# A change to a kernel

A Trainium2 kernel in raw Bass. Each change is traced through the code before it is run; then its result is given, and at the end why.

## The inputs

From the reference program:

~~~python
kernel_name = 'mk_adj_resnorm_d2_adj_256_1ca573'
~~~

The reference program's inputs, by name, type and shape:

~~~text
x: float32 [8, 2048, 256]
adj: float32 [8, 2048, 2048]
L0_gnn_weight: float32 [256, 256]
L0_gnn_bias: float32 [256]
L1_gnn_epsilon: float32 []
L1_gnn_W1: float32 [256, 1024]
L1_gnn_b1: float32 [1024]
L1_gnn_rms_weight: float32 [1024]
L1_gnn_W2: float32 [1024, 256]
L1_gnn_b2: float32 [256]
~~~

## The kernel

This version passes the check below. Parts that the changes do not touch are left out, as marked.

~~~python
from contextlib import ExitStack
import concourse.bass as bass
from concourse import mybir
F32 = mybir.dt.float32
F32R = mybir.dt.float32r
ALU = mybir.AluOpType
ACT = mybir.ActivationFunctionType
P = 128
QUADS = 4
QP = P // QUADS
LN_EPS = 1e-5
DEG_EPS = 1e-5
# ... lines 13 to 15 left out
def build(nc, x, adj, w0, bias0, eps, w1, b1, rms_w, w2, b2, y):
    B, N, D = x.shape
    H = w1.shape[1]
    NT = N // P
    CH = 512
    NJ = N // CH
    TPC = CH // P
    DK = D // P
    HK = H // P
    QW = N // QUADS
    UT = 2
    UPC = NT // UT
    UNITS = 2 * NJ * UPC
    RING = 3
# ... lines 30 to 37 left out
    with ExitStack() as both:
# ... lines 39 to 44 left out
        at = keep("at", [P, NT, N])
# ... lines 46 to 50 left out
        agg_in = in_at("agg_in", [P, 2, 2, DK, CH], 14, F32R)
        x1_offset = nc.sbuf_base
        x1 = keep("x1", [P, 2 * TPC, D])
        x1_rows = nc.alloc_sbuf_tensor_at("x1_rows", [P, QUADS, CH], F32, offset=x1_offset)
        sum_rows = keep("sum_rows", [P, N])
        agg_offset = nc.sbuf_base
        agg = keep("agg", [P, 2, DK, CH], F32R)
        agg_rows = nc.alloc_sbuf_tensor_at("agg_rows", [P, QUADS, CH], F32, offset=agg_offset)
# ... lines 59 to 63 left out
        psum = [both.enter_context(nc.psum_tensor(f"bank{i}", [P, CH], F32)) for i in range(8)]
# ... lines 65 to 67 left out
POOL_UNITS = ((1, 3, 5, 7), (1, 3), (3,), (2, 5), (3, 7), (2, 6), (2, 6), (1, 3, 6))
DVE_SUMS = (13,)
PART_TILES = 8
LATE_TILES = 2
FOLD_AT = (7, 2)
DEG_AT = (7, 5)
PART_AT = {(5, 2): [0], (5, 4): [1], (5, 6): [2], (6, 0): [3], (6, 2): [4], (6, 4): [5], (6, 6): [6], (7, 0): [7]}
NODE_LOAD_AT = {(1, 4): [8], (1, 7): [9], (2, 3): [10], (2, 6): [11], (3, 2): [12], (3, 5): [13], (4, 1): [14], (4, 4): [15]}
NODE_SUM_AT = {(1, 7): [8], (2, 3): [9], (2, 6): [10], (3, 2): [11], (3, 5): [12], (4, 1): [13], (4, 4): [14], (4, 7): [15]}
T_AT = {(5, 2): [0], (5, 4): [1], (5, 6): [2], (6, 0): [3], (6, 2): [4], (6, 4): [5], (6, 6): [6], (7, 0): [7],
# ... lines 78 to 88 stand in the diff
        g[k] for k in ("B", "N", "D", "NT", "CH", "NJ", "TPC", "DK", "UT", "UPC", "UNITS", "RING"))
    adj_rows, adj_nodes, x_rows, x_pairs, agg_scratch, x1_scratch = (
        g[k] for k in ("adj_rows", "adj_nodes", "x_rows", "x_pairs", "agg_scratch", "x1_scratch"))
    ident, psum, at, w1s, w2s, x1, x1_rows, sum_rows, agg_raw, agg, agg_rows = (
        g[k] for k in ("ident", "psum", "at", "w1s", "w2s", "x1", "x1_rows", "sum_rows", "agg_raw", "agg", "agg_rows"))
# ... lines 94 to 96 left out
    CPB = 2 * NJ
    LU = NJ * UPC
    XS = 4
    X1S = 2 * TPC
    PAIRS = NT // UT
    with ExitStack() as ctx:
# ... lines 103 to 108 left out
        unit_hi = sb("unit_hi", [P, RING, UT * CH], F32R)
        unit_lo = sb("unit_lo", [P, RING, UT * CH], F32R)
        w0s = sb("w0s", [P, DK, 2, D], F32R)
        fold = sb("fold", [P, P])
        bias = sb("bias", [P, D])
        eps_sb = sb("eps_sb", [P, 1])
        third = sb("third", [P, QUADS, CH])
        x_in = third[:, 0:2, :].rearrange("p q (s d) -> p (q s) d", d=D)
        part = sb("part", [P, NT, QUADS])
        sums = sb("sums", [P, NT])
        deg = sb("deg", [P, NT])
        dinv = sb("dinv", [P, NT])
        minus_half = sb("minus_half", [P, NT])
# ... lines 122 to 124 left out
        mean_var = sb("mean_var", [P, TPC, 2])
        var_eps = sb("var_eps", [P, TPC])
        rstd = sb("rstd", [P, TPC])
# ... lines 128 to 133 stand in the diff
        feat_rows = [nc.alloc_sbuf_tensor_at(f"feat_rows{i}", [P, QUADS, CH], F32,
                                             offset=feat_offset + i * QUADS * CH * 4)[:, :, :] for i in range(4)]
        feat_x = nc.alloc_sbuf_tensor_at("feat_x", [P, NT, 2, D], F32, offset=feat_offset)
# ... lines 137 to 143 stand in the diff
        sum_rows_in = sem("sum_rows_in")
        x_loaded = [sem(f"x_loaded{s}") for s in range(XS)]
        x_pair_in = [sem(f"x_pair_in{p}") for p in range(PAIRS)]
# ... lines 147 to 150 left out
        act_summed = sem("act_summed")
        dve_summed = sem("dve_summed")
        node_summed = sem("node_summed")
        transposed = sem("transposed")
        sums_folded = sem("sums_folded")
        deg_ready = sem("deg_ready")
        dinv_ready = sem("dinv_ready")
        hi_ready = sem("hi_ready")
        dve_lo = sem("dve_lo")
        pool_lo = sem("pool_lo")
        unit_free = sem("unit_free")
        feat_hi = sem("feat_hi")
        feat_lo = sem("feat_lo")
        agg_hi = sem("agg_hi")
        agg_lo = sem("agg_lo")
# ... lines 166 to 171 left out
        var_ready = sem("var_ready")
        veps_ready = sem("veps_ready")
        rstd_ready = sem("rstd_ready")
        x1_ready = sem("x1_ready")
        x1_stored = [sem(f"x1_stored{h}") for h in range(2)]
        eps_added = sem("eps_added")
        block = ctx.enter_context(nc.Block())
# ... lines 179 to 185 stand in the diff
            return ring[:, (b * UNITS + c * UPC + u) % RING, :].rearrange("p (t n) -> p t n", t=UT)
        def pool_splits(c, u):
            return u in POOL_UNITS[c]
        def pool_units(n):
            return sum(pool_splits(v // UPC, v % UPC) for v in range(n))
        POOL_TOTAL = pool_units(UNITS)
        def wait_lo(eng, b, n):
            p = pool_units(n)
            if n - p:
                eng.wait_ge(dve_lo, b * (UNITS - POOL_TOTAL) + n - p)
            if p:
                eng.wait_ge(pool_lo, b * POOL_TOTAL + p)
        def place_of(k, first):
            return FIRST_PLACES[k] if first else LATER_PLACES[k]
        def rows_here(b, k, first):
            s = place_of(k, first)
            loads = (FIRST_PLACES if first else LATER_PLACES)[:k + 1].count(s)
            if not first:
                loads += FIRST_PLACES.count(s) + (b - 1) * LATER_PLACES.count(s)
            return rows_in[s], loads * 16 * QUADS
        def late_rows_here(b, k):
            s = place_of(k, False)
            assert s == place_of(k, True) and k == max(n for n in range(NT) if FIRST_PLACES[n] == s)
            assert k == max(n for n in range(NT) if LATER_PLACES[n] == s)
            return rows_in[s], (FIRST_PLACES.count(s) + b * LATER_PLACES.count(s)) * 16 * QUADS
        def x_here(b, t):
            return x_loaded[t % XS], (b * (NT // XS) + t // XS + 1) * 16 * QUADS
        def rows_view(k, first):
            return places[place_of(k, first)]
        ACT_TILES = NT - len(DVE_SUMS)
        def first_sums(k):
            d = sum(n <= k for n in DVE_SUMS)
            if k in DVE_SUMS:
                return dve_summed, d
# ... lines 220 to 226 stand in the diff
                return [u - 5]
            if c == 2 and u == 0:
                return [TPC - 1]
            if 2 <= c < NJ and u >= 4:
                return [TPC * (c - 1) + u - 4]
            return []
        def biased_at(c, u):
            if c == NJ:
                return [TPC * (c - 1) + i for i in {1: [0, 1], 2: [2, 3]}.get(u, [])]
            if c == 1 and u >= 4:
                return [u - 4]
# ... lines 238 to 250 stand in the diff
                return [NJ - 1]
            return []
        @block.sync
        def _(sp):
# ... lines 255 to 257 left out
            with nc.allow_non_contiguous_dma(reason="a hidden unit's bias and weight go to its partition"):
# ... lines 259 to 263 left out
            def load_rows(b, k, first, *waits):
                rows = [adj_rows[b, k, q] for q in range(QUADS)]
                wait_all(*waits)
                for q in range(QUADS):
                    sp.dma_start(rows_view(k, first)[QP * q:QP * (q + 1), :, :], rows[q])\
                        .then_inc(rows_in[place_of(k, first)], 16)
            def load_first(k):
                before = max((n for n in range(k) if place_of(n, True) == place_of(k, True)), default=None)
                if place_of(k, True) == SUM_PLACE and before is None:
                    load_rows(0, k, True, (w0_ready, 1))
                elif before is None:
                    load_rows(0, k, True)
                else:
                    load_rows(0, k, True, first_sums(before), (transposed, before + 1))
# ... lines 278 to 291 left out
            def load_nodes(b, t):
                rows = [adj_nodes[b + 1, t, q] for q in range(QUADS)]
# ... lines 294 to 297 left out
                for q in range(QUADS):
                    sp.dma_start(sum_rows[QP * q:QP * (q + 1), :], rows[q]).then_inc(sum_rows_in, 16)
            def load_x_pair(b, p, *waits):
                src = [x_pairs[b, q][:, UT * p:UT * (p + 1), :] for q in range(QUADS)]
                wait_all(*waits)
                for q in range(QUADS):
                    dst = feat_x[QP * q:QP * (q + 1), UT * p:UT * (p + 1), 1, :]
                    sp.dma_start(dst, src[q]).then_inc(x_pair_in[p], 16)
            def load_x(b, t):
                src = [x_rows[b, t, q] for q in range(QUADS)]
                if t < XS:
                    third_last = max(n for n in range(NT) if LATER_PLACES[n] == THIRD)
                    assert third_last == max(n for n in range(NT) if FIRST_PLACES[n] == THIRD)
                    wait_all((transposed, b * NT + third_last + 1), (act_summed, ACT_TILES))
                else:
                    wait_all((summed, b * NT + t - XS + 2))
                for q in range(QUADS):
                    sp.dma_start(x_in[QP * q:QP * (q + 1), t % XS, :], src[q]).then_inc(x_loaded[t % XS], 16)
            def store_x1(b, j):
                dst = x1_scratch[b * NJ + j]
# ... lines 318 to 341 stand in the diff
                        for k in ROWS_AT.get((c, u), []):
                            load_later(b, k)
                        for p in X_PAIR_AT.get((c, u), []):
                            load_x_pair(b + 1, p, (unit_free, b * UNITS + (CPB - 1) * UPC + p + 1 + RING))
                if is_last:
                    load_for_dense()
            def load_for_dense():
                sp.wait_ge(x1_stored[0], B * (NJ // 2) * 16)
                sp.wait_ge(x1_stored[1], B * (NJ // 2) * 16)
                sp.wait_ge(feat_lo, B * 2 * NT)
# ... lines 352 to 354 left out
                wait_lo(sp, last_batch, LU + (NJ - 1) * UPC + 3)
# ... lines 356 to 364 left out
        def _(act):
            def sum_first(k):
                if k in DVE_SUMS:
                    return
                act.wait_ge(*rows_here(0, k, True))
                _, count = first_sums(k)
# ... lines 371 to 377 stand in the diff
                act.wait_ge(*rows_here(b + 1, k, False))
                act.wait_ge(act_summed, ACT_TILES + b * PART_TILES + k)
                for q in range(QUADS):
                    last = act.activation(y_ps[q][:, :], rows_view(k, False)[:, q, :], ACT.Copy,
                                          accum_out=part[:, k, q:q + 1])
                last.then_inc(act_summed, 1)
            def sum_nodes(b, t):
                act.wait_ge(sum_rows_in, (b * NODE_TILES + t - PART_TILES + 1) * 16 * QUADS)
# ... lines 386 to 393 stand in the diff
            def split_x1(b, t):
                act.wait_ge(unit_free, b * UNITS + LU - UPC + t // UT + 1 + RING)
# ... lines 396 to 409 stand in the diff
                        act.wait_ge(agg_stored[p], (b * (NJ // 2) + 1) * 16)
                elif c <= NJ:
                    act.wait_ge(y_ready, b * NT + TPC * c)
                elif c > NJ + 1:
                    act.wait_ge(agg_stored[c % 2], (b * (NJ // 2) + (c - NJ) // 2 + 1) * 16)
                for ob in range(DK):
                    if c < NJ:
                        last = act.copy(agg[:, 0, ob, :], agg_ps[c % 2][ob][:, :])
                    else:
                        last = act.copy(agg_rows[:, DK * (c % 2) + ob, :], agg_ps[c % 2][ob][:, :])
                last.then_inc(agg_hi if c < NJ else agg_lo, 1)
            def store_agg(b, c):
                act.wait_ge(agg_lo, b * CPB + c + 3)
                act.dma_start(agg_scratch[b * NJ + (c - NJ)],
                              agg_rows[:, DK * (c % 2):DK * (c % 2 + 1), :].rearrange("p k n -> p (k n)"))\
                    .then_inc(agg_stored[c % 2], 16)
            for stored in agg_stored:
# ... lines 427 to 448 stand in the diff
                        for p in X1_FEAT_AT.get((c, u), []):
                            for t in range(UT * p, UT * (p + 1)):
                                split_x1(b, t)
                        split_unit(b, c, u)
                        if not is_last:
                            for p in X_FEAT_AT.get((c, u), []):
                                for t in range(UT * p, UT * (p + 1)):
# ... lines 456 to 462 stand in the diff
                            wait_lo(act, b, LU + (NJ - 1) * UPC + 2)
                            act.copy(w1s[:, 0, :, :], w1_in).then_inc(w_hi, 1)
                            act.copy(w2s[:, :, 0, :], w2_in).then_inc(w_hi, 1)
                if is_last:
                    split_agg(b, CPB - 1)
                    store_agg(b, CPB - 1)
                    return
                for u in range(UPC):
                    if u == 2:
                        split_agg(b, CPB - 1)
                    if u == 3:
                        store_agg(b, CPB - 1)
                    unit(b + 1, CPB, u)
            over_batches(act, body)
        @block.gpsimd
        def _(pool):
            pool.memset(minus_half[:, :], -0.5)
            pool.memset(ln_eps[:, :], LN_EPS)
            pool.memset(fold[:, :], 0.0).then_inc(pool_consts, 1)
# ... lines 482 to 485 left out
            for n, s in enumerate(range(-(QUADS - 1), QUADS)):
                if n:
                    pool.wait_ge(pool_consts, 3 + n)
                pool.affine_select(out=fold[:, :], in_=fold[:, :], compare_op=ALU.not_equal, fill=1.0,
                                   base=-QP * s, pattern=[[-1, P]], channel_multiplier=1).then_inc(pool_consts, 1)
# ... lines 491 to 500 stand in the diff
                pool.tensor_tensor(x_in[:, t % XS, :], x_in[:, t % XS, :], bias[:, :], ALU.add).then_inc(biased, 1)
            def find_rstd(b, j):
                pool.wait_ge(var_ready, b * NJ + j + 1)
# ... lines 504 to 521 stand in the diff
                if not is_last:
                    for u in POOL_UNITS[0]:
                        split_unit(b + 1, 0, u)
            over_batches(pool, body)
        @block.vector
        def _(dve):
            dve.sem_inc(summed, 1)
            dve.sem_inc(agg_lo, 2)
            def transpose_rows(b, k, first):
                if k < NT - LATE_TILES:
# ... lines 532 to 537 stand in the diff
            def sum_first(k):
                if k not in DVE_SUMS:
                    return
                dve.wait_ge(*rows_here(0, k, True))
                dve.tensor_reduce(part[:, k, :], rows_view(k, True), axis=mybir.AxisListType.X, op=ALU.add)\
                    .then_inc(dve_summed, 1)
            def split_x(b, t):
                dve.wait_ge(feat_hi, b * 2 * NT + t + 1)
                dve.scalar_tensor_tensor(feat[:, t, 1, :], feat_x[:, t, 1, :], dinv[:, t:t + 1],
                                         feat[:, t, 0, :].bitcast(F32), op0=ALU.mult, op1=ALU.subtract)\
                    .then_inc(feat_lo, 1)
            def split_x1(b, t):
                dve.wait_ge(feat_hi, b * 2 * NT + NT + t + 1)
                dve.tensor_tensor(feat[:, t, 1, :], x1[:, t % X1S, :], feat[:, t, 0, :].bitcast(F32), ALU.subtract)\
                    .then_inc(feat_lo, 1)
            def split_unit(b, c, u):
# ... lines 554 to 563 stand in the diff
                    last = dve.tensor_scalar(deg[rows, 0:tiles], folded[rows, :, q], DEG_EPS, None, op0=ALU.add)
                if tiles < NT:
                    dve.wait_ge(node_summed, b * NODE_TILES)
                    last = dve.tensor_scalar(deg[:, tiles:NT], sums[:, tiles:NT], DEG_EPS, None, op0=ALU.add)
                last.then_inc(deg_ready, 1)
            def split_agg(b, c):
                if c >= NJ:
                    return
                dve.wait_ge(agg_hi, b * NJ + c + 1)
                for ob in range(DK):
                    last = dve.tensor_tensor(agg[:, 1, ob, :], agg_ps[c % 2][ob][:, :],
                                             agg[:, 0, ob, :].bitcast(F32), ALU.subtract)
                last.then_inc(agg_lo, 1)
# ... lines 577 to 597 stand in the diff
                        h = (t - X1S) // TPC
                        dve.wait_ge(x1_stored[h], (b * (NJ // 2) + 1) * 16)
                    if t == 0:
                        dve.wait_ge(transposed, (b + 1) * NT)
                    if t >= X1S:
                        dve.wait_ge(feat_lo, b * 2 * NT + NT + t - X1S + 1)
# ... lines 604 to 606 left out
                    dve.scalar_tensor_tensor(x1_t, y_ps[t % TPC][:, 0:D], dinv[:, t:t + 1], x_in[:, t % XS, :],
                                             op0=ALU.mult, op1=ALU.add).then_inc(summed, 1)
# ... lines 609 to 612 left out
                    last = dve.bn_aggr(mean_var[:, t % TPC, :], stats[:, :])
                    if t % TPC == TPC - 1:
                        last.then_inc(var_ready, 1)
                def normalise(j):
                    dve.wait_ge(rstd_ready, b * NJ + j + 1)
                    for i in range(TPC):
                        t = TPC * j + i
# ... lines 620 to 626 stand in the diff
                    first = TPC * j * step
                    diags = flat[:, first:first + tiles * step].rearrange("p (t w) -> p t w", w=step)[:, :, 0:P]
                    last = dve.scalar_tensor_tensor(diags, ident[:, :].unsqueeze(1).to_broadcast([P, tiles, P]),
                                                    eps_sb[:, 0:1], diags, op0=ALU.mult, op1=ALU.add)
                    if tiles < TPC:
                        t = TPC * j + tiles
                        diag = at[:, t, t * P:(t + 1) * P]
                        last = dve.scalar_tensor_tensor(diag, ident[:, :], eps_sb[:, 0:1], diag, op0=ALU.mult,
                                                        op1=ALU.add)
                    last.then_inc(eps_added, 1)
                def later_rows(k):
                    if k % TPC == 0:
                        wait_lo(dve, b, LU + UPC * (k // TPC + 1))
# ... lines 640 to 658 stand in the diff
                                find_deg(b + 1, PART_TILES)
                            for p in X_FEAT_AT.get((c, u), []):
                                for t in range(UT * p, UT * (p + 1)):
                                    split_x(b + 1, t)
                            for k in T_AT.get((c, u), []):
                                later_rows(k)
                        elif c == CPB - 1 and u == 4:
# ... lines 666 to 671 left out
                if is_last:
                    split_agg(b, CPB - 1)
                    return
                for u in range(UPC):
                    if u == 2:
                        split_agg(b, CPB - 1)
                    unit(b + 1, CPB, u)
                    for k in T_AT.get((CPB, u), []):
                        later_rows(k)
            over_batches(dve, body)
        @block.tensor
        def _(pe):
# ... lines 684 to 700 stand in the diff
                        for k in range(DK):
# ... lines 702 to 726 stand in the diff
                                              start=(t == 0 and part_of == 0), stop=False)
                        n = c * UPC + u + 1
                        if pool_splits(c, u):
                            pe.wait_ge(pool_lo, b * POOL_TOTAL + pool_units(n))
# ... lines 731 to 737 stand in the diff
                        last.then_inc(unit_free, 1)
            over_batches(pe, body)
def dense(nc, g):
    B, D, H, CH, NJ, TPC, DK, HK = (g[k] for k in ("B", "D", "H", "CH", "NJ", "TPC", "DK", "HK"))
# ... lines 742 to 746 left out
    with ExitStack() as ctx:
# ... lines 748 to 819 left out
        def used(m, o):
            return m * (NJ // 2) + o // 2
        @block.sync
        def _(sp):
            sp.dma_start(b2_sb[:, :], g["b2"].to_broadcast([P, D])).then_inc(b2_in, 16)
            def load_agg(m, o):
                src = agg_scratch[NJ * m + o]
                waits = (agg_stored[o % 2], (used(m, o) + 2) * 16), (agg_split, NJ * m + o - 1)
# ... lines 828 to 850 left out
        def _(act):
            def split_agg(m, o):
                act.wait_ge(agg_here[o % 2], (used(m, o) + 1) * 16)
                wait(act, h_done, (NJ * m + o - 1) * HK)
                act.copy(agg_in[:, o % 2, 0, :, :], agg_raw[:, o % 2, :, :]).then_inc(ahi_ready, 1)
            def activate(m, o, h):
# ... lines 857 to 862 left out
                act.copy(s_hi[:, h, :], cur).then_inc(shi_ready, 1)
# ... lines 864 to 895 left out
        def _(pool):
# ... lines 897 to 907 left out
            def step(m, o):
                i = NJ * m + o
                if there(m, o, 1):
                    pool.wait_ge(mean_ready, i)
                    pool.tensor_tensor(rms_inv[:, :], mean_sq[:, :], minus_half4[:, :], ALU.pow).then_inc(rms_ready, 1)
# ... lines 913 to 915 left out
                if there(m, o, 3):
                    pool.wait_ge(o_var, i - 2)
                    pool.tensor_tensor(vare[:, :], mv[:, :, 1], ln_eps4[:, :], ALU.add).then_inc(vare_ready, 1)
                    pool.wait_ge(vare_ready, i - 2)
                    pool.tensor_tensor(rstd2[:, :], vare[:, :], minus_half4[:, :], ALU.pow).then_inc(rstd2_ready, 1)
# ... lines 921 to 923 left out
                if there(m, o, 2):
                    p = o % 2
                    pool.wait_ge(x1_here[p], (used(m, o - 2) + 1) * 16)
# ... lines 927 to 931 left out
        def _(dve):
# ... lines 933 to 956 left out
            def add_up(m, o, t):
# ... lines 958 to 960 left out
                if t == 0:
                    dve.wait_ge(w2_done, (NJ * m + o + 1) * HK)
                    wait(dve, out_stored[o % 2], used(m, o) * TPC * 16)
                dve.wait_ge(x1_biased, n + 1)
                dve.tensor_tensor(v, bank[:, 0:D], x1_in[:, o % 2, t, :], ALU.add).then_inc(half_added, 1)
                dve.wait_ge(half_added, n + 1)
                dve.tensor_tensor(v, v, bank[:, D:2 * D], ALU.add).then_inc(o_read, 1)
# ... lines 968 to 971 left out
                last = dve.bn_aggr(mv[:, t, :], bstats[:, t, :])
                if t == TPC - 1:
                    last.then_inc(o_var, 1)
            def step(m, o):
# ... lines 976 to 978 left out
                if there(m, o, 1):
                    dve.wait_ge(sq_summed, i)
                    dve.tensor_scalar(mean_sq[:, :], sq_ps[:, 0:TPC], 1.0 / H, RMS_EPS, op0=ALU.mult,
                                      op1=ALU.add).then_inc(mean_ready, 1)
# ... lines 983 to 1009 left out
        def _(pe):
            pe.wait_ge(ones_set, 3)
            def sum_squares(m, o):
# ... lines 1013 to 1015 left out
                for t in range(TPC):
                    last = pe.matmul(sq_ps[:, t:t + 1], sum_sq[:, o % 2, t * P:(t + 1) * P], ones[:, 0:1],
                                     start=True, stop=True)
                last.then_inc(sq_summed, 1)
            def spread_rms(m, o):
# ... lines 1021 to 1023 left out
                for t in range(TPC):
                    last = pe.matmul(r_ps[:, t * P:(t + 1) * P], rms_inv[:, t:t + 1].to_broadcast([P, P]), ident[:, :],
                                     start=True, stop=True)
                last.then_inc(r_spread, 1)
            def step(m, o):
# ... lines 1029 to 1035 left out
                if there(m, o, 0):
                    for h in range(HK):
                        wait(pe, h_ready, i * HK + h - 1)
                        bank = h_ps[h % 2][:, :]
                        cols = slice(h * P, (h + 1) * P)
                        for k in range(DK):
                            pe.matmul(bank, w1s[:, 0, k, cols], a_hi[:, k, :], start=(k == 0), stop=False)
                            pe.matmul(bank, w1s[:, 0, k, cols], a_lo[:, k, :], start=False, stop=False)
                            last = pe.matmul(bank, w1s[:, 1, k, cols], a_hi[:, k, :], start=False, stop=(k == DK - 1))
                        last.then_inc(h_done, 1)
# ... lines 1046 to 1051 left out
                if there(m, o, 2):
# ... lines 1053 to 1059 left out
                    for h in range(HK):
                        pe.wait_ge(slo_ready, (i - 2) * HK + h + 1)
                        for t in range(TPC):
                            if h == 0 and banks is o_ps:
                                wait(pe, o_read, (i - 3) * TPC + t + 1)
                            cols = slice(t * P, (t + 1) * P)
                            pe.matmul(banks[t][:, :], s_hi[:, h, cols], w2s[:, h, :, :].rearrange("p s d -> p (s d)"),
                                      start=(h == 0), stop=False)
                            last = pe.matmul(banks[t][:, 0:D], s_lo[:, h, cols], w2s[:, h, 0, :],
                                             start=False, stop=(h == HK - 1))
                        last.then_inc(w2_done, 1)
# ... lines 1071 to 1098 left out
~~~

## The check

Each version is built for the chip and then run in the instruction-level simulator with its race detector on. The run must end, and the outputs must be finite and agree with the reference within bounds. A version can fail by a data race, a semaphore race, a deadlock, NaN or inf, wrong values, a read of memory that it has not written, or a refusal by the build. The simulator fills memory that was never written with NaN and refuses most reads of bytes that still belong to an earlier tile. The race detector takes semaphore waits and drains, with what follows from them, as order. Queue order serves between TensorE's matmuls and transposes, except in the row-tile case below; on another engine it does not order a compute instruction's write after an earlier compute instruction's read, whatever the distance. It also counts as data races, when nothing orders them, two engines on one PSUM bank and 32-partition quadrant, reads included; two matmuls from different row tiles of one tiling mode into one bank and quadrant; and two Pool instructions in which different Q7 cores both read or both write the same 16 partitions, the cores being counted from each operand's start partition. A wait on an engine's compute instruction covers its earlier compute instructions. Most reads of SBUF or PSUM bytes last written under another tensor's name are refused, padding included.

## Change 1, to the kernel above

~~~diff
--- before.py
+++ after.py
@@ -78,11 +78,15 @@
         (7, 2): [8], (7, 5): [9], (8, 0): [10], (8, 2): [11], (8, 4): [12], (8, 7): [13]}
 LATE_T_AT = {(1, 1): [14], (1, 4): [15]}
 ROWS_AT = {(4, 5): [0], (5, 0): [1], (5, 1): [2], (5, 2): [3], (5, 4): [4], (5, 6): [5], (6, 0): [6], (6, 2): [7],
-           (6, 4): [8], (6, 6): [9], (7, 0): [10], (7, 1): [11], (7, 4): [12], (7, 6): [13], (8, 2): [14], (8, 7): [15]}
-EARLY_PAIRS = 1
+           (6, 4): [8], (6, 6): [9], (7, 0): [10], (7, 2): [11], (7, 4): [12], (8, 0): [13], (8, 2): [14], (8, 7): [15]}
+FIRST_ORDER = ((0, 0), (0, 1), (0, 2), (0, 3), (1, 0), (1, 1), (1, 2), (1, 3), (0, 4), (0, 5), (1, 4), (1, 5),
+               (0, 6), (0, 7), (1, 6), (1, 7))
+FIRST_NODE_LOAD_AT = {**NODE_LOAD_AT, (1, 7): [], (2, 1): [9], (2, 3): [], (2, 4): [10], (2, 6): [], (2, 7): [11]}
+FIRST_NODE_SUM_AT = {**NODE_SUM_AT, (1, 7): [], (2, 1): [8], (2, 3): [], (2, 4): [9], (2, 6): [], (2, 7): [10]}
+FIRST_LATE_T_AT = {(1, 5): [15], (1, 7): [14]}
 EPS_AT = {(2, 3): [0], (3, 3): [1], (5, 2): [2], (5, 5): [3]}
-X_PAIR_AT = {(7, 1): [0], (7, 2): [1], (7, 3): [2], (7, 4): [3], (7, 5): [4], (7, 6): [5], (7, 7): [6], (8, 0): [7]}
-X_FEAT_AT = {(7, 7): [0], (8, 0): [1], (8, 1): [2], (8, 2): [3], (8, 3): [4], (8, 4): [5], (8, 6): [6], (8, 7): [7]}
+X_PAIR_AT = {(7, 1): [0], (7, 2): [1], (7, 3): [2], (7, 4): [3], (7, 5): [4], (7, 6): [5], (7, 7): [6, 7]}
+X_FEAT_AT = {(8, u): [u] for u in range(8)}
 X1_FEAT_AT = {(3, 3): [0], (3, 4): [1], (3, 5): [2], (3, 6): [3], (4, 2): [4], (4, 3): [5], (4, 6): [6], (4, 7): [7]}
 def aggregate(nc, g):
     B, N, D, NT, CH, NJ, TPC, DK, UT, UPC, UNITS, RING = (
@@ -128,6 +132,7 @@
         w0_in = sum_rows[:, 0:DK * D].rearrange("p (k d) -> p k d", d=D)
         w1_in = x1[:, :, :].rearrange("p (k i) n -> p k (i n)", k=DK)
         w2_in = sum_rows[:, :].rearrange("p (h d) -> p h d", d=D)
+        spare = at[:, 0:2 * QUADS, (NT - LATE_TILES) * P:N]
         agg_ps = [[psum[2 * s + ob] for ob in range(DK)] for s in range(2)]
         y_ps = psum[4:8]
         fold_ps = psum[7]
@@ -137,7 +142,9 @@
         places = [third[:, :, :], x1_rows[:, :, :], agg_rows[:, :, :], *feat_rows,
                   sum_rows[:, :].rearrange("p (q f) -> p q f", q=QUADS)]
         THIRD, X1_PLACE, AGG_PLACE, FEAT_PLACE, SUM_PLACE = 0, 1, 2, 3, 7
-        FIRST_PLACES = [3, 4, 5, 6, 0, 2, 1, 7, 3, 4, 5, 6, 0, 2, X1_PLACE, SUM_PLACE]
+        FIRST_PLACES = [3, 4, 5, 6, THIRD, AGG_PLACE, X1_PLACE, SUM_PLACE,
+                        5, 6, SUM_PLACE, X1_PLACE, THIRD, AGG_PLACE, X1_PLACE, SUM_PLACE]
+        EARLY = LU // NJ + UPC // 2
         LATER_PLACES = [THIRD, SUM_PLACE, X1_PLACE] * 5 + [SUM_PLACE]
         NODE_TILES = NT - PART_TILES
         rows_in = [sem(f"rows_in{s}") for s in range(len(places))]
@@ -179,7 +186,12 @@
         def over_batches(eng, body):
             for b in range(B):
                 body(b, b == last_batch)
-        def at_unit(c, u):
+        def unit_of(b, c, u):
+            return FIRST_ORDER[c * UPC + u] if b == 0 and c < 2 else (c, u)
+        def early(b, c, u):
+            return b == 0 and c * UPC + u < EARLY
+        def at_unit(b, slot_c, slot_u):
+            c, u = unit_of(b, slot_c, slot_u)
             j = c % NJ
             return at[:, UT * u:UT * u + UT, j * CH:(j + 1) * CH]
         def ring_view(ring, b, c, u):
@@ -220,7 +232,9 @@
             return act_summed, k + 1 - d
         def later_sums(b, k):
             return act_summed, ACT_TILES + (b - 1) * PART_TILES + k + 1
-        def scaled_at(c, u):
+        def scaled_at(b, c, u):
+            if b == 0 and c in (1, 2) and (c, u) < (2, 4):
+                return {(2, 1): [0, 1], (2, 2): [2, 3]}.get((c, u), [])
             if c == NJ:
                 return [TPC * (c - 1) + i for i in {3: [0, 1], 4: [2, 3]}.get(u, [])]
             if c == 1 and u >= 5:
@@ -238,13 +252,17 @@
             if 2 <= c < NJ and 3 <= u < 7:
                 return [TPC * (c - 1) + u - 3]
             return []
-        def normalised_at(c, u):
+        def normalised_at(b, c, u):
+            if b == 0 and c == 2:
+                return [0] if u == 4 else []
             if 2 <= c <= NJ and u == 1:
                 return [c - 2]
             if c == NJ and u == 6:
                 return [NJ - 1]
             return []
-        def stored_at(c, u):
+        def stored_at(b, c, u):
+            if b == 0 and c == 2:
+                return [0] if u == 5 else []
             if 2 <= c <= NJ and u == 2:
                 return [c - 2]
             if c == NJ and u == 7:
@@ -318,24 +336,26 @@
                 src = x1[:, TPC * (j % 2):TPC * (j % 2 + 1), :].rearrange("p t d -> p (t d)")
                 sp.wait_ge(x1_ready, b * NT + TPC * (j + 1))
                 sp.dma_start(dst, src).then_inc(x1_stored[j % 2], 16)
-            for k in range(NT):
-                load_first(k)
-            for p in range(PAIRS):
-                s = FEAT_PLACE + p // 2
-                used = max(n for n in range(NT) if FIRST_PLACES[n] == s)
-                load_x_pair(0, p, (act_summed, used + 1), (transposed, used + 1))
+            def load_first_pair(p):
+                used = max(n for n in range(NT) if FIRST_PLACES[n] == FEAT_PLACE + p // 2)
+                load_x_pair(0, p, first_sums(used), (transposed, used + 1))
+            for n in range(NJ):
+                for k in range(TPC * n, TPC * (n + 1)):
+                    load_first(k)
+                for p in range(UT * n, UT * (n + 1)):
+                    load_first_pair(p)
             def body(b, is_last):
                 for c in range(1, CPB + 1):
                     for u in range(UPC):
                         if (c, u) == (1, 0):
                             for t in range(XS):
                                 load_x(b, t)
-                        for t in NODE_LOAD_AT.get((c, u), []) if not is_last else []:
+                        for t in (NODE_LOAD_AT if b else FIRST_NODE_LOAD_AT).get((c, u), []) if not is_last else []:
                             load_nodes(b, t)
-                        for t in scaled_at(c, u):
+                        for t in scaled_at(b, c, u):
                             if t + XS < NT:
                                 load_x(b, t + XS)
-                        for j in stored_at(c, u):
+                        for j in stored_at(b, c, u):
                             store_x1(b, j)
                         if is_last:
                             continue
@@ -371,7 +391,8 @@
                 if k:
                     act.wait_ge(act_summed, count - 1)
                 for q in range(QUADS):
-                    last = act.activation(y_ps[q][:, :], rows_view(k, True)[:, q, :], ACT.Copy,
+                    last = act.activation(spare[:, 2 * q:2 * q + 2, :],
+                                          rows_view(k, True)[:, q, :].rearrange("p (t n) -> p t n", t=2), ACT.Copy,
                                           accum_out=part[:, k, q:q + 1])
                 last.then_inc(act_summed, 1)
             def sum_part(b, k):
@@ -386,8 +407,10 @@
                 act.activation(sum_rows[:, :], sum_rows[:, :], ACT.Copy, accum_out=sums[:, t:t + 1])\
                     .then_inc(node_summed, 1)
             def split_x(b, t):
-                if t == 0:
-                    act.wait_ge(dinv_ready, b + 1)
+                if b == 0 and t % TPC == 0:
+                    act.wait_ge(dinv_ready, t // TPC + 1)
+                elif t == 0:
+                    act.wait_ge(dinv_ready, b + NJ)
                 act.wait_ge(x_pair_in[t // UT], (b + 1) * 16 * QUADS)
                 act.activation(feat[:, t, 0, :], feat_x[:, t, 1, :], ACT.Copy,
                                scale=dinv[:, t:t + 1]).then_inc(feat_hi, 1)
@@ -396,14 +419,15 @@
                 act.wait_ge(x1_ready, b * NT + t + 1)
                 act.copy(feat[:, t, 0, :], x1[:, t % X1S, :]).then_inc(feat_hi, 1)
             def split_unit(b, c, u):
-                if c < NJ and u == 0:
-                    act.wait_ge(transposed, b * NT + TPC * (c + 1))
+                chunk, part_of = unit_of(b, c, u)
+                if chunk < NJ and part_of == 0:
+                    act.wait_ge(transposed, b * NT + TPC * (chunk + 1))
                 if c >= NJ and u == 0:
                     act.wait_ge(eps_added, b * NJ + c - NJ + 1)
                 act.wait_ge(unit_free, b * UNITS + c * UPC + u + 1)
-                act.copy(ring_view(unit_hi, b, c, u), at_unit(c, u)).then_inc(hi_ready, 1)
+                act.copy(ring_view(unit_hi, b, c, u), at_unit(b, c, u)).then_inc(hi_ready, 1)
             def split_agg(b, c):
-                act.wait_ge(unit_free, b * UNITS + UPC * (c + 1) + RING)
+                act.wait_ge(unit_free, b * UNITS + (UPC * (c + 1) if b or c else 2 * UPC - 2) + RING)
                 if c == 0:
                     act.wait_ge(transposed, NT - LATE_TILES)
                     for p in range(2):
@@ -427,22 +451,48 @@
                 act.sem_inc(stored, 16)
             act.wait_ge(consts_in, 5 * 16)
             act.copy(w0s[:, :, 0, :], w0_in).then_inc(w0_hi, 1)
-            for k in range(NT):
-                sum_first(k)
-            for p in range(EARLY_PAIRS):
-                for t in range(UT * p, UT * (p + 1)):
+            def sum_tiles(*tiles):
+                for k in tiles:
+                    sum_first(k)
+            def split_group(g):
+                for t in range(TPC * g, TPC * (g + 1)):
                     split_x(0, t)
+            def slots(*numbers):
+                for n in numbers:
+                    split_unit(0, n // UPC, n % UPC)
+            sum_tiles(0, 1, 2, 3)
+            split_group(0)
+            slots(0, 1)
+            sum_tiles(4, 5, 6, 7)
+            split_group(1)
+            slots(2, 3)
+            sum_tiles(8)
+            slots(4)
+            sum_tiles(9)
+            slots(5)
+            sum_tiles(10)
+            slots(6)
+            sum_tiles(11)
+            slots(7)
+            split_group(2)
+            slots(8, 9)
+            sum_tiles(12)
+            slots(10)
+            sum_tiles(14)
+            slots(11)
+            sum_tiles(15)
+            split_group(3)
             def unit(b, c, u):
                 for p in X_FEAT_AT.get((c, u), []) if c == CPB else []:
                     for t in range(UT * p, UT * (p + 1)):
                         split_x(b, t)
                 split_unit(b, c % CPB, u)
-            for u in range(UPC):
-                unit(0, CPB, u)
             def body(b, is_last):
                 for c in range(1, CPB):
                     for u in range(UPC):
-                        if u == 2:
+                        if early(b, c, u):
+                            continue
+                        if u == (2 if b or c > 1 else 6):
                             split_agg(b, c - 1)
                         if c > NJ and u == 3:
                             store_agg(b, c - 1)
@@ -456,7 +506,7 @@
                                     split_x(b + 1, t)
                             for k in PART_AT.get((c, u), []):
                                 sum_part(b, k)
-                            for t in NODE_SUM_AT.get((c, u), []):
+                            for t in (NODE_SUM_AT if b else FIRST_NODE_SUM_AT).get((c, u), []):
                                 sum_nodes(b, t)
                         elif c == CPB - 1 and u == 2:
                             act.wait_ge(w_in, 2 * 16)
@@ -491,10 +541,10 @@
             pool.wait_ge(consts_in, 5 * 16)
             def split_unit(b, c, u):
                 pool.wait_ge(hi_ready, b * UNITS + c * UPC + u + 1)
-                pool.tensor_tensor(ring_view(unit_lo, b, c, u), at_unit(c, u),
+                pool.tensor_tensor(ring_view(unit_lo, b, c, u), at_unit(b, c, u),
                                    ring_view(unit_hi, b, c, u).bitcast(F32), ALU.subtract).then_inc(pool_lo, 1)
             def invert(b):
-                pool.wait_ge(deg_ready, b + 2)
+                pool.wait_ge(deg_ready, b + NJ + 1)
                 pool.tensor_tensor(dinv[:, :], deg[:, :], minus_half[:, :], ALU.pow).then_inc(dinv_ready, 1)
             def add_bias(b, t):
                 pool.wait_ge(*x_here(b, t))
@@ -504,18 +554,29 @@
                 pool.tensor_tensor(var_eps[:, :], mean_var[:, :, 1], ln_eps[:, :], ALU.add).then_inc(veps_ready, 1)
                 pool.wait_ge(veps_ready, b * NJ + j + 1)
                 pool.tensor_tensor(rstd[:, :], var_eps[:, :], minus_half[:, 0:TPC], ALU.pow).then_inc(rstd_ready, 1)
-            pool.wait_ge(deg_ready, 1)
-            pool.tensor_tensor(dinv[:, :], deg[:, :], minus_half[:, :], ALU.pow).then_inc(dinv_ready, 1)
-            for u in POOL_UNITS[0]:
-                split_unit(0, 0, u)
+            def invert_group(g):
+                tiles = slice(TPC * g, TPC * (g + 1))
+                pool.wait_ge(deg_ready, g + 1)
+                pool.tensor_tensor(dinv[:, tiles], deg[:, tiles], minus_half[:, tiles], ALU.pow).then_inc(dinv_ready, 1)
+            def slots(first, end):
+                for n in range(first, end):
+                    if pool_splits(n // UPC, n % UPC):
+                        split_unit(0, n // UPC, n % UPC)
+            invert_group(0)
+            slots(0, 2)
+            invert_group(1)
+            slots(2, 8)
+            invert_group(2)
+            slots(8, 12)
+            invert_group(3)
             def body(b, is_last):
                 for c in range(1, CPB):
                     for u in range(UPC):
                         if (c, u) == DEG_AT and not is_last:
                             invert(b)
-                        for j in normalised_at(c, u):
+                        for j in normalised_at(b, c, u):
                             find_rstd(b, j)
-                        if pool_splits(c, u):
+                        if pool_splits(c, u) and not early(b, c, u):
                             split_unit(b, c, u)
                         for t in biased_at(c, u):
                             add_bias(b, t)
@@ -532,6 +593,8 @@
                     dve.wait_ge(*rows_here(b, k, first))
                 else:
                     dve.wait_ge(*late_rows_here(b, k))
+                if b == 0 and k >= NT - LATE_TILES:
+                    dve.wait_ge(act_summed, ACT_TILES)
                 src = rows_view(k, first).rearrange("p q (t c) -> p q t c", c=QP)
                 dst = at[:, :, k * P:(k + 1) * P].rearrange("p t (q a) -> p q t a", a=QP)
                 dve.transpose(dst, src).then_inc(transposed, 1)
@@ -554,10 +617,18 @@
                 if pool_splits(c, u):
                     return
                 dve.wait_ge(hi_ready, b * UNITS + c * UPC + u + 1)
-                dve.tensor_tensor(ring_view(unit_lo, b, c, u), at_unit(c, u),
+                dve.tensor_tensor(ring_view(unit_lo, b, c, u), at_unit(b, c, u),
                                   ring_view(unit_hi, b, c, u).bitcast(F32), ALU.subtract).then_inc(dve_lo, 1)
+            def find_group(g):
+                dve.wait_ge(sums_folded, g + 1)
+                tiles = slice(TPC * g, TPC * (g + 1))
+                folded = fold_ps[:, TPC * g * QUADS:TPC * (g + 1) * QUADS].rearrange("p (t q) -> p t q", q=QUADS)
+                for q in range(QUADS):
+                    rows = slice(q * QP, (q + 1) * QP)
+                    last = dve.tensor_scalar(deg[rows, tiles], folded[rows, :, q], DEG_EPS, None, op0=ALU.add)
+                last.then_inc(deg_ready, 1)
             def find_deg(b, tiles):
-                dve.wait_ge(sums_folded, b + 1)
+                dve.wait_ge(sums_folded, b + NJ)
                 folded = fold_ps[:, 0:tiles * QUADS].rearrange("p (t q) -> p t q", q=QUADS)
                 for q in range(QUADS):
                     rows = slice(q * QP, (q + 1) * QP)
@@ -577,21 +648,46 @@
             dve.wait_ge(w0_hi, 1)
             dve.tensor_tensor(w0s[:, :, 1, :], w0_in, w0s[:, :, 0, :].bitcast(F32), ALU.subtract)\
                 .then_inc(w0_ready, 1)
-            for k in range(NT):
-                sum_first(k)
-                if k < NT - LATE_TILES:
+            def transpose_tiles(*tiles):
+                for k in tiles:
+                    sum_first(k)
                     transpose_rows(0, k, True)
-            find_deg(0, NT)
-            for p in range(EARLY_PAIRS):
-                for t in range(UT * p, UT * (p + 1)):
+            def split_group(g):
+                for t in range(TPC * g, TPC * (g + 1)):
                     split_x(0, t)
+            def slots(*numbers):
+                for n in numbers:
+                    split_unit(0, n // UPC, n % UPC)
+            transpose_tiles(0, 1, 2, 3)
+            find_group(0)
+            split_group(0)
+            slots(0, 1)
+            transpose_tiles(4, 5, 6, 7)
+            find_group(1)
+            split_group(1)
+            slots(2, 3)
+            transpose_tiles(8)
+            slots(4)
+            transpose_tiles(9)
+            slots(5)
+            transpose_tiles(10)
+            slots(6)
+            transpose_tiles(11)
+            slots(7)
+            find_group(2)
+            split_group(2)
+            slots(8, 9)
+            transpose_tiles(12)
+            slots(10)
+            transpose_tiles(13)
+            slots(11)
+            find_group(3)
+            split_group(3)
             def unit(b, c, u):
                 for p in X_FEAT_AT.get((c, u), []):
                     for t in range(UT * p, UT * (p + 1)):
                         split_x(b, t)
                 split_unit(b, c % CPB, u)
-            for u in range(UPC):
-                unit(0, CPB, u)
             def body(b, is_last):
                 def add_up(t):
                     if t == X1S or t == X1S + TPC:
@@ -620,7 +716,7 @@
                         dve.tensor_scalar(x1[:, t % X1S, :], x1[:, t % X1S, :], mean_var[:, i, 0:1], rstd[:, i:i + 1],
                                           op0=ALU.subtract, op1=ALU.mult).then_inc(x1_ready, 1)
                 def add_eps(j):
-                    wait_lo(dve, b, UPC * (j + 1))
+                    wait_lo(dve, b, UPC * (j + 1) if b or j else 2 * UPC)
                     step = N + P
                     flat = at[:, :, :].rearrange("p t n -> p (t n)")
                     tiles = TPC if j + 1 < NJ else TPC - 1
@@ -640,19 +736,21 @@
                     transpose_rows(b + 1, k, False)
                 for c in range(1, CPB):
                     for u in range(UPC):
+                        if early(b, c, u):
+                            continue
                         for j in EPS_AT.get((c, u), []):
                             add_eps(j)
-                        if u == 2:
+                        if u == (2 if b or c > 1 else 6):
                             split_agg(b, c - 1)
-                        for t in scaled_at(c, u):
+                        for t in scaled_at(b, c, u):
                             add_up(t)
-                        for i in normalised_at(c, u):
+                        for i in normalised_at(b, c, u):
                             normalise(i)
                         for p in X1_FEAT_AT.get((c, u), []):
                             for t in range(UT * p, UT * (p + 1)):
                                 split_x1(b, t)
                         split_unit(b, c, u)
-                        for k in LATE_T_AT.get((c, u), []):
+                        for k in (LATE_T_AT if b else FIRST_LATE_T_AT).get((c, u), []):
                             transpose_rows(b, k, False)
                         if not is_last:
                             if (c, u) == DEG_AT:
@@ -684,17 +782,22 @@
             pe.sem_inc(unit_free, RING)
             pe.wait_ge(w0_ready, 1)
             pe.wait_ge(pool_consts, 3 + 2 * QUADS - 1)
-            pe.wait_ge(act_summed, ACT_TILES)
-            pe.wait_ge(dve_summed, len(DVE_SUMS))
             def fold_sums(tiles):
                 pe.matmul(fold_ps[:, 0:tiles * QUADS], fold[:, :], part[:, 0:tiles, :].rearrange("p t q -> p (t q)"),
                           start=True, stop=True).then_inc(sums_folded, 1)
-            fold_sums(NT)
+            def fold_group(g):
+                pe.wait_ge(*first_sums(max(k for k in range(TPC * (g + 1)) if k not in DVE_SUMS)))
+                if any(k < TPC * (g + 1) for k in DVE_SUMS):
+                    pe.wait_ge(dve_summed, sum(k < TPC * (g + 1) for k in DVE_SUMS))
+                tiles = slice(TPC * g, TPC * (g + 1))
+                pe.matmul(fold_ps[:, TPC * g * QUADS:TPC * (g + 1) * QUADS], fold[:, :],
+                          part[:, tiles, :].rearrange("p t q -> p (t q)"), start=True, stop=True)\
+                    .then_inc(sums_folded, 1)
             def body(b, is_last):
                 def times_w(j):
-                    pe.wait_ge(agg_lo, b * CPB + j + 3)
+                    pe.wait_ge(agg_hi, b * NJ + j + 1)
                     if j == 0:
-                        pe.wait_ge(deg_ready, 1)
+                        pe.wait_ge(deg_ready, NJ)
                     pe.wait_ge(summed, b * NT + TPC * j + 1)
                     for i in range(TPC):
                         cols = slice(i * P, (i + 1) * P)
@@ -702,25 +805,32 @@
                             for s in range(2):
                                 pe.matmul(y_ps[i][:, 0:D], agg[:, 0, k, cols], w0s[:, k, s, :],
                                           start=(k == 0 and s == 0), stop=False)
+                    pe.wait_ge(agg_lo, b * CPB + j + 3)
+                    for i in range(TPC):
+                        cols = slice(i * P, (i + 1) * P)
+                        for k in range(DK):
                             last = pe.matmul(y_ps[i][:, 0:D], agg[:, 1, k, cols], w0s[:, k, 0, :],
                                              start=False, stop=(k == DK - 1))
                         last.then_inc(y_ready, 1)
                 for c in range(CPB):
                     for u in range(UPC):
-                        if u == (1 if c == NJ else 2) and 1 <= c <= NJ:
+                        if b == 0 and (c, u) in ((0, 0), (0, 2), (1, 0), (1, 4)):
+                            fold_group(((0, 0), (0, 2), (1, 0), (1, 4)).index((c, u)))
+                        if u == (7 if b == 0 and c == 1 else 1 if c == NJ else 2) and 1 <= c <= NJ:
                             times_w(c - 1)
                         if (c, u) == FOLD_AT and not is_last:
                             pe.wait_ge(*later_sums(b + 1, PART_TILES - 1))
                             fold_sums(PART_TILES)
-                        if u == 0:
-                            pe.wait_ge(agg_lo, b * CPB + c + 1)
+                        chunk, pair = unit_of(b, c, u)
+                        if pair == 0:
+                            pe.wait_ge(agg_lo, b * CPB + chunk + 1)
                         pe.wait_ge(hi_ready, b * UNITS + c * UPC + u + 1)
-                        if c % NJ == 0:
-                            pe.wait_ge(feat_lo, b * 2 * NT + c // NJ * NT + UT * (u + 1))
+                        if chunk % NJ == 0:
+                            pe.wait_ge(feat_lo, b * 2 * NT + chunk // NJ * NT + UT * (pair + 1))
                         hi, lo = ring_view(unit_hi, b, c, u), ring_view(unit_lo, b, c, u)
-                        outs = [agg_ps[c % 2][ob][:, :] for ob in range(DK)]
+                        outs = [agg_ps[chunk % 2][ob][:, :] for ob in range(DK)]
                         for tt in range(UT):
-                            t = UT * u + tt
+                            t = UT * pair + tt
                             for ob in range(DK):
                                 for part_of in range(2):
                                     pe.matmul(outs[ob], feat[:, t, part_of, ob * P:(ob + 1) * P], hi[:, tt, :],
@@ -731,7 +841,7 @@
                         else:
                             pe.wait_ge(dve_lo, b * (UNITS - POOL_TOTAL) + n - pool_units(n))
                         for tt in range(UT):
-                            t = UT * u + tt
+                            t = UT * pair + tt
                             for ob in range(DK):
                                 last = pe.matmul(outs[ob], feat[:, t, 0, ob * P:(ob + 1) * P], lo[:, tt, :],
                                                  start=False, stop=(t == NT - 1))
~~~

### Trace

1. Diff, in order.
 - Tables: ROWS_AT, X_PAIR_AT and X_FEAT_AT are retimed; FIRST_ORDER and the FIRST_* tables are new for batch 0.
 - `spare` is a view of `at`, tiles 0-7, columns 1792-2047.
 - FIRST_PLACES is reordered; EARLY is added.
 - `unit_of`, `early` and `at_unit(b, ...)` map slots to chunk and pair.
 - `scaled_at`, `normalised_at` and `stored_at` get batch-0 cases.
 - sync: row loads and x pairs are interleaved per group.
 - ACT: first sums write `spare` instead of `y_ps`; `dinv_ready` per group; `split_agg` count; prologue by slots.
 - Pool: `invert_group`, slots, `deg_ready` offsets.
 - DVE: `find_group`, prologue, act_summed wait for late tiles, `add_eps` count.
 - PE: `fold_group` into bank 7; `times_w` split into a hi part and a lo part; unit order.

2. Constants: FIRST_PLACES has 16 entries, so NT=16, N=2048, NJ=4, TPC=4, UPC=8, UNITS=64, LU=32, EARLY=8+4=12. Slots 0-11 are issued in the prologues; the bodies skip (1,0) to (1,3).

3. Row places. Do loads overwrite rows still in use? Tile 8 takes place 5 (before=2): act_summed 3, transposed 3. Tile 14 takes X1 (before=11): act_summed 12, transposed 12. Tile 15 takes SUM (before=10). Pairs 4,5 wait on tile 8 (act_summed 9, transposed 9), pairs 6,7 on tile 9. The asserts in `late_rows_here` hold: X1 last at 14, SUM last at 15, in both lists. Closed by `first_sums(before), (transposed, before + 1)`.

4. `spare`. Each q writes [P,2,256], 512 elements, matching the rearranged input. The next tile waits `act_summed, count - 1`, ordering the rewrite. Tiles 14 and 15 are transposed over it at (1,7) and (1,5), after `dve.wait_ge(act_summed, ACT_TILES)` = 15. Chunk 3 units wait transposed 16. Closed.

5. Bank 7. Can PE's `fold_group(1)` meet DVE's `find_group(0)` read? PE slots 0 and 1 first wait feat_lo 2 and 4, incremented by DVE after `find_group(0)`. Group 2 (slot 8) follows the feat_lo 8 wait of slot 3, group 3 (slot 12) the feat_lo 12 wait of slot 9. `times_w(0)` waits `deg_ready, NJ`. The Trainium skill's PSUM page says one `first_mm` clears a whole bank's bits, not its data; the earlier fold columns are finished single matmuls, so nothing is lost.

6. Deadlock in the prologue? ACT: sums 0-3, `dinv_ready` 1 from Pool, from deg_ready 1, from sums_folded 1, from act_summed 4. Slots 0,1 then feed Pool slot 1. `fold_group(1)` comes after PE slots 0,1, which have their lo parts. Middle: slot 7's hi lets Pool pass slots(2,8) to `invert_group(2)`; PE reaches slot 8 after slots 0-7. Last: slot 11 on ACT needs PE slot 8 done, which needs feat_lo 10 from DVE's `split_group(2)`; available. Slot 12 does `fold_group(3)` with act_summed 15 and dve_summed 1; Pool then inverts group 3. It drains.

7. `split_agg(0,0)` at (1,6) waits unit_free 14+3. Chunk 0's last pair, (0,7), is slot 13, so 14 units cover it. `times_w(0)` at slot 15 waits agg_hi 1, then agg_lo 3; each y bank holds one group, so splitting hi and lo keeps the sum. Slot 16 reuses banks 0,1 after agg_lo 3. Closed.

8. Layer-norm schedule of batch 0. `scaled_at(0,...)`: (2,1) gives [0,1], (2,2) gives [2,3]. The override holds only for `(c, u) < (2, 4)`, so (2,4) falls through to `TPC * (c - 1) + u - 4`-style lines for c=2: [4]. `normalised_at(0,2,4)` gives [0].
 Question: is group 0's `mean_var` still intact at (2,4)? DVE's loop runs `for t in scaled_at(b, c, u): add_up(t)` before `for i in normalised_at(b, c, u): normalise(i)`. `add_up(4)` ends in `dve.bn_aggr(mean_var[:, t % TPC, :], ...)`, t % TPC = 0. `mean_var` is `[P, TPC, 2]`, one buffer. So tile 4's statistics replace tile 0's before `normalise(0)` reads `mean_var[:, 0, 0:1]`.

9. Does Pool order against it? Pool's `find_rstd(0)`, also at (2,4), waits var_ready 1, raised by `add_up(3)`, then reads `mean_var[:, :, 1]`. The DVE write in `add_up(4)` needs a wait on something Pool signals after that read: veps_ready, rstd_ready, or a later Pool increment. DVE's printed `rstd_ready` wait stands only inside `normalise`, after `add_up(4)`. Pool's bias for tile 4 is at (2,3), before `find_rstd(0)`, so a biased wait does not cover the read. y_ready for tile 4 comes from `times_w(1)` at PE (2,2), which waits agg_hi, summed and agg_lo, none from this Pool read. Lines 604-606 and 609-612 are left out; a wait there on the rstd or normalise of group 0 would stop DVE only if Pool could not advance, and tile 0's mean would still be overwritten.

10. Same-engine side: `bn_aggr` of tile 4 carries no increment (only t % TPC == TPC-1 does), and `normalise(0)` reads its output shortly after. The Trainium skill's VectorE page warns that a same-engine read-after-write needs a semaphore. The rstd_ready wait descends from `add_up(3)`, so it does not order this pair.

11. Was this separated before? Groups were normalised at u == 1 and the next group's first add came at u == 4, so `normalise` and Pool's read always preceded the overwrite. The batch-0 case moves normalising to u == 4, behind the add. Other moves: store at (2,5) follows x1_ready; `add_eps(0)` at (2,3) waits all 16 lo parts; both close.

12. Weighing: Pool's read of `mean_var` and DVE's overwrite are unordered on the printed lines, and the DVE read follows its own unsignalled write. Tile 0 would also be normalised with tile 4's mean, a value fault seen only in the output comparison. The unordered accesses are met first, in batch 0 at unit (2,4). Forecast: a data race on `mean_var`.

Verdict before the run: it fails with a data race (chance of passing: 5 in 100).

### Result

The version failed with a data race.

~~~text
RaceCondition: Single-core race (core 0)
WRITE(mean_var) without proper synchronization with prior op READ(mean_var) which is Pool instruction #34, but this WRITE is only synchronized with Pool instructions through #33.
Prior Instruction I-4823 :  PL TensorTensor wait:S[var_ready]>=1 out=[dt.float32@var_eps_set:[[4, 128], [1, 4]]] in=[dt.float32@mean_var_set+1:[[8, 128], [2, 4]], dt.float32@ln_eps_set:[[4, 128], [1, 4]]] op=AluOpType.add  update:S[veps_ready]++1
Current Instruction I-5653 : DVE BNStatsAggregate out=[dt.float32@mean_var_set:[[8, 128], [1, 2]]] in=[dt.float32@stats_set:[[6, 128], [1, 6]]] 
~~~

## Trying a fix

Steps 8 and 9 found it: I-4823 is `find_rstd(0)`'s Pool #34 read of `mean_var`, I-5653 is `add_up(4)`'s `bn_aggr`, covered only through #33. The repair must put `normalise(0)`'s `rstd_ready` wait before that write; moving `normalised_at` to (2,3) does so.

~~~diff
--- before.py
+++ after.py
@@ -255,5 +255,5 @@
         def normalised_at(b, c, u):
             if b == 0 and c == 2:
-                return [0] if u == 4 else []
+                return [0] if u == 3 else []
             if 2 <= c <= NJ and u == 1:
                 return [c - 2]
~~~

At (2,3), after `add_up(3)` and before `add_up(4)`, DVE waits for `rstd_ready` 1, which follows Pool's read, and tile 0 keeps its own mean. Pool reaches `find_rstd(0)` before its (2,3) split and tile 4's bias, so no cycle appears; the store at (2,5) still follows. DVE's own write after read likely rests on left-out waits inside `add_up`. The main risk is another fault in batch 0's reordered schedule that this race hid. Chance of passing: 77 in 100.

The patched version passed the check.

The run confirms that normalising group 0 at (2,3) removes the reported race and that no second fault shows; the patched version was not run on a chip. The hunk cures the fault. It gives up one unit of slack: DVE now meets the `rstd_ready` wait at (2,3) instead of (2,4). The store stays at (2,5), and the rest of the change is kept. That the waits inside `add_up` order DVE's own accesses was a guess at left-out lines.

## Why change 1 failed

Rule, from the check's message: a write needs a wait that covers the other engine's earlier read. The only printed DVE wait on `rstd_ready` stands in `normalise`, so it has to come before the next group's first `add_up`. Before the change it did, because group 0 was normalised at (2,1).

A chip could be harmed: engines run independently by the Trainium skill, so Pool may read tile 4's variance in place of tile 0's, and by code order tile 0 would be normalised with tile 4's mean (not run).

The trace in hindsight. Steps 8 and 9 decided it: the slot collision, then the missing order between the two engines.

Step 11 is false in "the next group's first add came at u == 4": at c == NJ = 4 `scaled_at` takes its offsets from `{3: [0, 1], 4: [2, 3]}`, added to `TPC * (c - 1)`, so group 3's first add is at u 3, and group 3 is normalised at u 6, not u 1. The order it draws from this, normalising before the next add, still holds.

Step 9's aside on lines 604-606 and 609-612 rested on unprinted code; the failing run settles that no wait there covers the read. The aside is also false where it says that a wait on the normalise of group 0 "would stop DVE only if Pool could not advance": DVE itself issues `normalise(0)` after `add_up(4)`, so such a wait would never end, whatever Pool does.

The second fault of steps 8 and 10, `normalise(0)` reading tile 4's statistics, was not reported; the patched version lacks it, since `normalise(0)` precedes `add_up(4)`.

To carry over. When a schedule table moves a consumer of a buffer reused every TPC tiles, list within the new unit which call runs first, and check that the wait covering the other engine's read comes before the next write to the same slot.
